# A change to a kernel

A Trainium2 kernel in Tile for eight cores. Each change is traced through the code before it is run; then its result is given, and at the end why.

## The inputs

From the reference program:

~~~python
kernel_name = 'mk_sandwich_d1_jaxref_r4_7fc7d1'
_drawn_inputs = setup_float32
def setup_float32(seed: int=0):
    np.random.seed(seed)
    _w = jnp.asarray
    def _L0_attn_setup():
        import jax, jax.numpy as jnp
        import numpy as np
        B, S, D = (2, 512, 256)
        H = 16
        HD = D // H
        SCALE = HD ** (-0.5)
        key = jax.random.key(0)
        ks = jax.random.split(key, 9)
        init = lambda k, shape: jax.random.normal(k, shape, dtype=jnp.float32) * (1.0 / np.sqrt(shape[-1]))
        return {'x': jax.random.normal(ks[0], (B, S, D), dtype=jnp.float32), 'wq': init(ks[1], (D, D)), 'bq': jnp.zeros((D,), jnp.float32), 'wk': init(ks[2], (D, D)), 'bk': jnp.zeros((D,), jnp.float32), 'wv': init(ks[3], (D, D)), 'bv': jnp.zeros((D,), jnp.float32), 'wo': init(ks[4], (D, D)), 'bo': jnp.zeros((D,), jnp.float32)}
    _L0_attn_in = _L0_attn_setup()
    def _L0_ffn_setup():
        import jax, jax.numpy as jnp
        import numpy as np
        TOP_K = 2
        key = jax.random.key(0)
        ks = jax.random.split(key, 6)
        B, S, D, E = (8, 1024, 256, 8)
        s = 1.0 / np.sqrt(D)
        return {'x': jax.random.normal(ks[0], (B, S, D), dtype=jnp.float32), 'Wr': jax.random.normal(ks[1], (D, E), dtype=jnp.float32) * s, 'br': jnp.zeros((E,), dtype=jnp.float32), 'W1': jax.random.normal(ks[2], (E, D, D), dtype=jnp.float32) * s, 'b1': jnp.zeros((E, D), dtype=jnp.float32), 'W2': jax.random.normal(ks[3], (E, D, D), dtype=jnp.float32) * s, 'b2': jnp.zeros((E, D), dtype=jnp.float32)}
    _L0_ffn_in = _L0_ffn_setup()
    _d = {'L0_attn_x': _L0_attn_in['x'], 'L0_attn_wq': _L0_attn_in['wq'], 'L0_attn_bq': _L0_attn_in['bq'], 'L0_attn_wk': _L0_attn_in['wk'], 'L0_attn_bk': _L0_attn_in['bk'], 'L0_attn_wv': _L0_attn_in['wv'], 'L0_attn_bv': _L0_attn_in['bv'], 'L0_attn_wo': _L0_attn_in['wo'], 'L0_attn_bo': _L0_attn_in['bo'], 'L0_ffn_Wr': _L0_ffn_in['Wr'], 'L0_ffn_br': _L0_ffn_in['br'], 'L0_ffn_W1': _L0_ffn_in['W1'], 'L0_ffn_b1': _L0_ffn_in['b1'], 'L0_ffn_W2': _L0_ffn_in['W2'], 'L0_ffn_b2': _L0_ffn_in['b2']}
    _x0 = _d['L0_attn_x']
    _d['L0_attn_x'] = jax.random.normal(jax.random.fold_in(jax.random.key(0), 1), (4, 2048, 256), dtype=_x0.dtype)
    del _x0
    return _d
def setup_float32(seed=0):
    import zlib
    import numpy as np
    out = dict(_drawn_inputs(seed))
    spreads = {'L0_attn_bq': (0.0, 0.1),
     'L0_attn_bk': (0.0, 0.1),
     'L0_attn_bv': (0.0, 0.1),
     'L0_attn_bo': (0.0, 0.1),
     'L0_ffn_br': (0.0, 0.1),
     'L0_ffn_b1': (0.0, 0.1),
     'L0_ffn_b2': (0.0, 0.1)}
    factors = {}
    for name, (base, spread) in spreads.items():
        noise = np.random.default_rng([zlib.crc32(name.encode()), seed]).standard_normal(out[name].shape)
        drawn = base * np.exp(spread * noise) if base else spread * noise
        out[name] = jnp.asarray(drawn.astype(out[name].dtype))
    for name, factor in factors.items():
        out[name] = (out[name] * factor).astype(out[name].dtype)
    return out
def setup_inputs():
    return {k: jnp.asarray(v).astype(jnp.bfloat16) for k, v in setup_float32(0).items()}
~~~

## The kernel

This version passes the check below.

~~~python
import contextlib
from collections import deque
import ml_dtypes
import numpy as np
import concourse.bass as bass
import concourse.tile as tile
from concourse import mybir
from concourse.masks import make_identity
BF = mybir.dt.bfloat16
F32 = mybir.dt.float32
U32 = mybir.dt.uint32
I32 = mybir.dt.int32
ACTF = mybir.ActivationFunctionType
ALU = mybir.AluOpType
AX = mybir.AxisListType
PSUM = bass.MemoryType.PSUM
ENG = mybir.EngineType
D = 256
H = 16
NU = 8
EPS = 1e-5
SBANKS = 3
SEGMENTS = [[0], [1, 2, 3, 4], [5, 6, 7]]
PHASES = [[0, 1, 2, 3, 4, 5], [6], [7]]
SENDS = [[0, 1, 2, 3, 4, 5], [6], [7]]
BIG = 3.0e38
SAFE = 280.0
def input_shard_spec():
    return {"L0_attn_x": (("core_a", "core_b"), None, None)}
def score_tiles():
    tiles, rot = [], 0
    for seg in SEGMENTS:
        streams = []
        for r in range(4):
            pieces = []
            for u in seg:
                for g in range(4):
                    pieces.append((u, 2 * u, 4 * g + r, 128, 0))
                for g in range(4):
                    pieces.append((u, 2 * u + 1, 4 * g + r, 64, 64))
                for j in range(2 * u):
                    for g in range(4):
                        pieces.append((u, j, 4 * g + r, 128, 0))
            banks, cur, used = [], [], 0
            for pc in pieces:
                if used + pc[3] > 512:
                    banks.append(cur)
                    cur, used = [], 0
                cur.append((used, pc))
                used += pc[3]
            banks.append(cur)
            streams.append(banks)
        order = []
        for i in range(max(len(s) for s in streams)):
            for r in range(4):
                if i < len(streams[r]):
                    order.append((r, streams[r][i]))
        tiles += [order[i : i + SBANKS] for i in range(0, len(order), SBANKS)]
    return tiles
def kernel(tc, ins, outs):
    nc = tc.nc
    out = outs[0]
    xs = ins["L0_attn_x"][0]
    with contextlib.ExitStack() as st:
        const = st.enter_context(tc.tile_pool(name="const", bufs=1))
        work = st.enter_context(tc.tile_pool(name="work", bufs=3))
        small = st.enter_context(tc.tile_pool(name="small", bufs=10))
        tmp = st.enter_context(tc.tile_pool(name="tmp", bufs=1))
        sqp = st.enter_context(tc.tile_pool(name="sqp", bufs=3))
        ppool = st.enter_context(tc.tile_pool(name="ppool", bufs=8))
        ps_s = st.enter_context(tc.tile_pool(name="ps_s", bufs=2, space=PSUM))
        ps_o = st.enter_context(tc.tile_pool(name="ps_o", bufs=1, space=PSUM))
        ps_m = st.enter_context(tc.tile_pool(name="ps_m", bufs=1, space=PSUM))
        st.enter_context(tc.manual_schedule(engines={ENG.PE, ENG.Activation, ENG.DVE, ENG.Pool}))
        xw = [const.tile([128, 2, D], BF, name=f"xw{i}") for i in range(8)]
        def load_x(i):
            src = xs[256 * i : 256 * i + 256, :]
            nc.sync.dma_start(out=xw[i][:], in_=src.rearrange("(j q) d -> q j d", q=128))
        wraw = {nm: const.tile([128, 2, D], BF, name=nm) for nm in ("wq", "wk", "wv", "wo")}
        def load_w(eng, nm):
            eng.dma_start(out=wraw[nm][:], in_=ins[f"L0_attn_{nm}"].rearrange("(k p) n -> p k n", p=128))
        braw = const.tile([1, 2, D], BF, name="braw")
        bv_bc = const.tile([128, D], BF, name="bv_bc")
        bo_bc = const.tile([128, D], BF, name="bo_bc")
        xown = const.tile([128, NU, D], BF, name="xown")
        x0c = const.tile([128, 2], BF, name="x0c")
        wr_b = const.tile([128, 2, 8], BF, name="wr_b")
        br_b = const.tile([1, 8], BF, name="br_b")
        maskc = const.tile([128, 64], BF, name="maskc")
        load_x(0)
        load_w(nc.sync, "wk")
        nc.gpsimd.dma_start(out=braw[:, 0, :], in_=ins["L0_attn_bq"][None, :])
        nc.gpsimd.dma_start(out=braw[:, 1, :], in_=ins["L0_attn_bk"][None, :])
        load_x(1)
        load_w(nc.sync, "wq")
        load_w(nc.sync, "wv")
        nc.sync.dma_start(out=bv_bc[:], in_=ins["L0_attn_bv"][None, :].to_broadcast([128, D]))
        k_ = np.arange(128)[:, None]
        q_ = np.arange(64)[None, :]
        mtab = np.stack([np.where(k_ <= q_, BIG, 0.0), np.where(k_ - 64 <= q_, BIG, 0.0)])
        mtab = nc.inline_tensor(mtab.astype(ml_dtypes.bfloat16), name="mtab")
        c_ = np.arange(256)[None, :]
        ftab = np.stack([np.where(c_ <= 128 * (k_ // 64) + 64 * p + k_ % 64, 0.0, -BIG) for p in range(2)])
        ftab = nc.inline_tensor(ftab.astype(ml_dtypes.bfloat16), name="ftab")
        fmask = const.tile([128, 256], BF, name="fmask")
        p_pe = nc.tensor.partition_id() % 2
        p_sp = nc.sync.partition_id() % 2
        nc.sync.dma_start(out=maskc[:], in_=mtab[bass.ds(p_sp, 1), :, :].rearrange("a p o -> p (a o)"))
        for i in range(2, 8):
            load_x(i)
        for v in range(2):
            src = xs.rearrange("(u s) d -> s u d", s=256)[bass.ds(p_sp * 64 + 128 * v, 64), :, :]
            nc.sync.dma_start(out=xown[64 * v : 64 * v + 64, :, :], in_=src)
        nc.sync.dma_start(out=fmask[:], in_=ftab[bass.ds(p_sp, 1), :, :].rearrange("a p o -> p (a o)"))
        load_w(nc.sync, "wo")
        nc.sync.dma_start(out=bo_bc[:], in_=ins["L0_attn_bo"][None, :].to_broadcast([128, D]))
        nc.sync.dma_start(
            out=x0c[:],
            in_=xs[0:1, :].rearrange("a (k p) -> p (a k)", p=128),
            allow_slow_non_contiguous=True,
        )
        nc.sync.dma_start(out=wr_b[:], in_=ins["L0_ffn_Wr"].rearrange("(k p) n -> p k n", p=128))
        nc.sync.dma_start(out=br_b[:], in_=ins["L0_ffn_br"][None, :])
        one1 = const.tile([1, 1], F32, name="one1")
        nc.vector.memset(one1[:], 1.0)
        actw = const.tile([1, 1], F32, name="actw")
        nc.scalar.activation(actw[:], one1[:], ACTF.Exp)
        zer = const.tile([128, 512], BF, name="zer")
        nc.vector.memset(zer[:], 0.0)
        wpad = {nm: const.tile([128, 2, 4, 4, 32], BF, name=nm + "p") for nm in ("wk", "wq")}
        nc.vector.memset(wpad["wk"][:], 0.0)
        nc.vector.memset(wpad["wq"][:], 0.0)
        ones16 = const.tile([H, 1], F32, name="ones16")
        nc.gpsimd.memset(ones16[:], 1.0)
        brow = const.tile([1, 2, 4, 4, 32], BF, name="brow")
        nc.gpsimd.memset(brow[:], 0.0)
        nc.gpsimd.memset(brow[:, 1, :, :, 16:17], 1.0)
        ones128 = const.tile([1, 128], BF, name="ones128")
        nc.gpsimd.memset(ones128[:], 1.0)
        onesq = const.tile([128, 128], F32, name="onesq")
        mhalf = const.tile([128, 8], F32, name="mhalf")
        nc.gpsimd.memset(mhalf[:], -0.5)
        one1b = const.tile([1, 1], BF, name="one1b")
        nc.gpsimd.memset(one1b[:], 1.0)
        ident = const.tile([128, 128], BF, name="ident")
        make_identity(nc, ident[:])
        nc.gpsimd.memset(onesq[:], 1.0)
        idle = ps_s.tile([128, SBANKS, 512], F32, name="s_ps", tag="s")
        def dummy(n):
            for i in range(n):
                nc.tensor.matmul(idle[:, 0, :], lhsT=zer[:, 0:128], rhs=zer[:], start=True, stop=True)
        dummy(8)
        for i, nm in ((1, "wk"), (0, "wq")):
            for kd in range(2):
                nc.scalar.copy(
                    wpad[nm][:, kd, :, :, 0:16],
                    wraw[nm][:, kd, :].rearrange("p (g h e) -> p g h e", g=4, h=4),
                )
            nc.scalar.copy(
                brow[:, i, :, :, 0:16], braw[:, i, :].rearrange("o (g h e) -> o g h e", g=4, h=4)
            )
        bqk = const.tile([128, 2, 4], F32, name="bqk")
        def bias_cols():
            bps = ps_o.tile([128, 8], F32, name="bps", tag="o")
            for i in range(2):
                for g in range(4):
                    nc.tensor.matmul(
                        bps[:, i * 4 + g : i * 4 + g + 1],
                        lhsT=brow[:, i, g, :, :].rearrange("o h e -> o (h e)"),
                        rhs=one1b[:],
                        start=True,
                        stop=True,
                    )
            nc.vector.tensor_copy(bqk[:].rearrange("p a g -> p (a g)"), bps[:])
        at_end = [None]
        def rstd_of(mv, n, eps=EPS):
            P = mv.shape[0]
            ve = small.tile([P, n], F32, name="ve", tag=f"ve{P}_{n}")
            rs = small.tile([P, n], F32, name="rs", tag=f"rs{P}_{n}")
            (nc.vector if at_end[0] is not None else nc.gpsimd).tensor_scalar(ve[:], mv[:, :, 1], eps, None, ALU.add)
            nc.gpsimd.tensor_tensor(rs[:], ve[:], mhalf[0:P, 0:n], ALU.pow)
            return rs
        def stats(src_list):
            P = src_list[0].shape[0]
            n = len(src_list)
            mv = small.tile([P, n, 2], F32, name="mv", tag=f"mv{P}_{n}")
            for i, s in enumerate(src_list):
                bs = small.tile([P, 6], F32, name="bs", tag=f"bs{P}")
                nc.vector.bn_stats(bs[:], s)
                nc.vector.bn_aggr(mv[:, i, :], bs[:])
            return mv
        startup = [True, 0]
        def misc(shape, dt, name):
            startup[1] ^= 1
            if startup[0] and not startup[1]:
                return ps_o.tile(shape, dt, name=name, tag="o")
            return ps_m.tile(shape, dt, name=name, tag="m")
        KT = [[const.tile([128, 2, 256], BF, name=f"KT{i}_{a}") for a in range(2)] for i in range(8)]
        QT = [const.tile([128, 4, 128], BF, name=f"QT{i}") for i in range(8)]
        VA = [const.tile([128, 2, H, 32], BF, name=f"VA{i}") for i in range(8)]
        norms = const.tile([128, 8, 3, 4, 4], F32, name="norms")
        sel = const.tile([128, 4], BF, name="sel")
        nc.vector.memset(sel[:], 0.0)
        for r in range(4):
            nc.vector.memset(sel[32 * r : 32 * r + 16, r : r + 1], 1.0)
        def project(i):
            mv = stats([xw[i][:, 0, :], xw[i][:, 1, :]])
            rs = rstd_of(mv, 2)
            yield 2, 0
            xn = work.tile([128, 2, D], BF, name="xn")
            for t in range(2):
                nc.vector.tensor_scalar(
                    xn[:, t, :], xw[i][:, t, :], mv[:, t, 0:1], rs[:, t : t + 1], ALU.subtract, ALU.mult
                )
            nc.gpsimd.memset(VA[i][:, :, :, 16:32], 1.0)
            yield 1, 1.0
            if i == 0:
                tp = ps_s.tile([128, 2, 256], BF, name="tp0", tag="s")[:]
            else:
                bank = misc([128, 512], F32, "tp")
                tp = bank[:, 0:256].bitcast(BF).rearrange("p (k t) -> p k t", k=2)
                copy_out = add_norms(bank[:, 256:512])
            for kd in range(2):
                for t in range(2):
                    nc.tensor.transpose(
                        tp[:, kd, t * 128 : t * 128 + 128], xn[:, t, kd * 128 : kd * 128 + 128], ident[:]
                    )
            xT = work.tile([128, 2, 256], BF, name="xT")
            nc.vector.tensor_copy(xT[:], tp)
            if i > 0:
                copy_out()
            own = xT[:].rearrange("p k (t v q) -> p k t v q", t=2, v=2)
            yield 1, 1.1
            def k_mm(kp, g):
                for kd in range(2):
                    nc.tensor.matmul(
                        kp,
                        lhsT=wpad["wk"][:, kd, g, :, :].rearrange("p h e -> p (h e)"),
                        rhs=xT[:, kd, :],
                        start=kd == 0,
                        stop=kd == 1,
                    )
            def q_mm(qp):
                for g in range(4):
                    for kd in range(2):
                        nc.tensor.matmul(
                            qp[:, g, :].rearrange("p (t q) -> p t q", t=2),
                            lhsT=wpad["wq"][:, kd, g, :, :].rearrange("p h e -> p (h e)"),
                            rhs=own[:, kd, :, bass.ds(p_pe, 1), :].rearrange("p t a q -> p t (a q)"),
                            start=kd == 0,
                            stop=kd == 1,
                        )
            def k_evac(kp, gp):
                nc.vector.tensor_tensor(
                    KT[i][gp][:],
                    kp,
                    bqk[:, 1, 2 * gp : 2 * gp + 2].unsqueeze(2).to_broadcast([128, 2, 256]),
                    ALU.add,
                )
            def q_evac(qp):
                nc.vector.tensor_tensor(
                    QT[i][:], qp, bqk[:, 0, :].unsqueeze(2).to_broadcast([128, 4, 128]), ALU.add
                )
            if i == 0:
                s1 = ps_s.tile([128, SBANKS, 512], F32, name="s_ps", tag="s")
                kp = s1[:, 0, :].rearrange("p (b t) -> p b t", b=2)
                k_mm(kp[:, 0, :], 2)
                k_mm(kp[:, 1, :], 3)
                k_evac(kp, 1)
                qp = ps_o.tile([128, 4, 128], F32, name="qp", tag="o")
                q_mm(qp)
                q_evac(qp)
                s2 = ps_s.tile([128, SBANKS, 512], F32, name="s_ps", tag="s")
                for g in range(2):
                    k_mm(s2[:, g, 0:256], g)
                for g in range(2):
                    nc.scalar.activation(
                        KT[i][0][:, g, :],
                        s2[:, g, 0:256],
                        ACTF.Identity,
                        bias=bqk[:, 1, g : g + 1],
                    )
            else:
                qp = misc([128, 4, 128], F32, "qp")
                q_mm(qp[:])
                q_evac(qp[:])
                for gp in range(2):
                    yield 1, 1.2
                    kp = misc([128, 2, 256], F32, "kp")
                    for g2 in range(2):
                        k_mm(kp[:, g2, :], gp * 2 + g2)
                    k_evac(kp[:], gp)
            yield 1, 1.2
            vp = misc([128, 2, 256], F32, "vp")
            for t in range(2):
                for kd in range(2):
                    nc.tensor.matmul(
                        vp[:, t, :],
                        lhsT=xT[:, kd, t * 128 : t * 128 + 128],
                        rhs=wraw["wv"][:, kd, :],
                        start=kd == 0,
                        stop=kd == 1,
                    )
            nc.vector.tensor_tensor(
                VA[i][:, :, :, 0:16],
                vp[:].rearrange("p t (h e) -> p t h e", h=H),
                bv_bc[:].rearrange("p (h e) -> p h e", h=H).unsqueeze(1).to_broadcast([128, 2, H, 16]),
                ALU.add,
            )
        def square(i):
            sqk = sqp.tile([128, 4, 256], BF, name="sqk")
            for gp in range(2):
                nc.gpsimd.tensor_tensor(sqk[:, 2 * gp : 2 * gp + 2, :], KT[i][gp][:], KT[i][gp][:], ALU.mult)
                yield 2, 0
            sqq = sqp.tile([128, 4, 128], BF, name="sqq")
            nc.gpsimd.tensor_tensor(sqq[:], QT[i][:], QT[i][:], ALU.mult)
            squares.append((i, sqk, sqq))
            yield 0, 0
        squares = []
        def add_norms(bank):
            copies = []
            for k in range(min(2, len(squares))):
                i, sqk, sqq = squares.pop(0)
                np_ = bank[:, 48 * k : 48 * k + 48].rearrange("p (a g r) -> p a g r", a=3, g=4)
                for a, sq in enumerate((sqk[:, :, 0:128], sqk[:, :, 128:256], sqq[:])):
                    for g in range(4):
                        nc.tensor.matmul(np_[:, a, g, :], lhsT=sq[:, g, :], rhs=sel[:], start=True, stop=True)
                copies.append((norms[:, i], np_))
            def copy_out():
                for dst, src in copies:
                    nc.vector.tensor_copy(dst, src)
            return copy_out
        W1 = [const.tile([128, 2, D], BF, name=f"W1_{k}") for k in range(2)]
        W2 = [const.tile([128, 2, D], BF, name=f"W2_{k}") for k in range(2)]
        b1c = const.tile([128, 2, 2], BF, name="b1c")
        b1f = const.tile([128, 2, 2], F32, name="b1f")
        b2r = const.tile([128, 2, D], BF, name="b2r")
        b2s = const.tile([128, D], F32, name="b2s")
        def split3(c):
            sp = work.tile([128, 2, 4], BF, name="sp3")
            r = work.tile([128, 2], F32, name="sp3r")
            nc.gpsimd.tensor_copy(sp[:, :, 0], c[:])
            nc.gpsimd.tensor_tensor(r[:], c[:], sp[:, :, 0], ALU.subtract)
            nc.gpsimd.tensor_copy(sp[:, :, 1], r[:])
            nc.gpsimd.tensor_tensor(r[:], r[:], sp[:, :, 1], ALU.subtract)
            nc.gpsimd.tensor_copy(sp[:, :, 2], r[:])
            return sp
        def col_times(sp, w, brow_):
            ps = ps_m.tile([128, 2, 4], F32, name="colps", tag="m")
            for m in range(2):
                ch = slice(m * 128, m * 128 + 128)
                nc.tensor.matmul(ps[:, m, 3:4], lhsT=brow_[:, ch], rhs=one1b[:], start=True, stop=True)
                for k in range(2):
                    nc.tensor.matmul(
                        ps[:, m, 0:3], lhsT=w[:, k, ch], rhs=sp[:, k, 0:3], start=k == 0, stop=k == 1
                    )
            c = work.tile([128, 2], F32, name="colc")
            nc.vector.tensor_reduce(c[:], ps[:], AX.X, ALU.add)
            return c
        def col_norm(c):
            sq = work.tile([128, 2, 2], F32, name="csq")
            nc.gpsimd.tensor_copy(sq[:, 0, :], c[:])
            nc.gpsimd.tensor_tensor(sq[:, 1, :], c[:], c[:], ALU.mult)
            yield 2, 0.7
            ps = ps_m.tile([128, 2, 2], F32, name="csum", tag="m")
            nc.tensor.matmul(
                ps[:].rearrange("p a k -> p (a k)"),
                lhsT=onesq[:],
                rhs=sq[:].rearrange("p a k -> p (a k)"),
                start=True,
                stop=True,
            )
            mo = work.tile([128, 2], F32, name="cmo")
            nc.vector.tensor_reduce(mo[:], ps[:], AX.X, ALU.add)
            nc.vector.tensor_scalar(mo[:], mo[:], 1.0 / D, None, ALU.mult)
            yield 1, 0
            ve = work.tile([128, 1], F32, name="cve")
            nc.gpsimd.tensor_tensor(ve[:], mo[:, 0:1], mo[:, 0:1], ALU.mult)
            nc.gpsimd.tensor_tensor(ve[:], mo[:, 1:2], ve[:], ALU.subtract)
            nc.gpsimd.tensor_scalar(ve[:], ve[:], EPS, None, ALU.add)
            rs = work.tile([128, 1], F32, name="crs")
            nc.gpsimd.tensor_tensor(rs[:], ve[:], mhalf[:, 0:1], ALU.pow)
            yield 2, 0
            n = work.tile([128, 2], F32, name="cn")
            nc.vector.tensor_scalar(n[:], c[:], mo[:, 0:1], rs[:], ALU.subtract, ALU.mult)
            return n
        def route():
            wr32 = const.tile([128, 2, 8], F32, name="wr32")
            x0f = const.tile([128, 2], F32, name="x0f")
            nc.gpsimd.tensor_copy(wr32[:], wr_b[:])
            nc.gpsimd.tensor_copy(x0f[:], x0c[:])
            yield 1, 0
            n = yield from col_norm(x0f)
            sp = split3(n)
            yield 2, 0.7
            c = col_times(sp, wraw["wv"], bv_bc[0:1, :])
            sp = split3(c)
            yield 2, 0.7
            c = col_times(sp, wraw["wo"], bo_bc[0:1, :])
            yield 1, 0
            n = yield from col_norm(c)
            x1 = const.tile([128, 2], F32, name="x10")
            nc.vector.tensor_tensor(x1[:], n[:], x0f[:], ALU.add)
            yield 1, 0
            n = yield from col_norm(x1)
            yield 2, 0.7
            lg = ps_m.tile([1, 8], F32, name="lg", tag="m")
            for k in range(2):
                nc.tensor.matmul(lg[:], lhsT=n[:, k : k + 1], rhs=wr32[:, k, :], start=k == 0, stop=k == 1)
            sc = work.tile([1, 8], F32, name="sc")
            nc.vector.tensor_tensor(sc[:], lg[:], br_b[:], ALU.add)
            mx = work.tile([1, 8], F32, name="mx")
            ix = const.tile([1, 8], U32, name="ix")
            nc.vector.max_with_indices(mx[:], ix[:], sc[:])
            for k in range(2):
                e = nc.values_load(ix[0:1, k : k + 1], engines=[ENG.SP], min_val=0, max_val=7)
                nc.sync.dma_start(
                    out=W1[k][:],
                    in_=ins["L0_ffn_W1"][bass.ds(e, 1), :, :].rearrange("a (k p) n -> p (a k) n", p=128),
                )
                nc.sync.dma_start(
                    out=W2[k][:],
                    in_=ins["L0_ffn_W2"][bass.ds(e, 1), :, :].rearrange("a (k p) n -> p (a k) n", p=128),
                )
                nc.sync.dma_start(
                    out=b1c[:, k, :],
                    in_=ins["L0_ffn_b1"][bass.ds(e, 1), :].rearrange("a (k p) -> p (a k)", p=128),
                    allow_slow_non_contiguous=True,
                )
                nc.sync.dma_start(
                    out=b2r[:, k, :], in_=ins["L0_ffn_b2"][bass.ds(e, 1), :].to_broadcast([128, D])
                )
            yield 5, 0
            nc.gpsimd.tensor_copy(b1f[:], b1c[:])
            nc.gpsimd.tensor_tensor(b2s[:], b2r[:, 0, :], b2r[:, 1, :], ALU.add)
        tiles = score_tiles()
        nt = len(tiles)
        onat = [const.tile([128, D], BF, name=f"onat{u}") for u in range(NU)]
        npieces = [sum(1 for tl in tiles for _, b in tl for _, pc in b if pc[0] == u) for u in range(NU)]
        need_pair = [max(pc[0] for _, b in tl for _, pc in b) for tl in tiles]
        pe_cols = [0]
        def emit_qk(t, fill=0):
            ps = ps_s.tile([128, SBANKS, 512], F32, name="s_ps", tag="s")
            while fill > 0:
                w = min(fill, 512)
                nc.tensor.matmul(ps[:, 0, 0:w], lhsT=zer[:, 0:128], rhs=zer[:, 0:w], start=True, stop=True)
                fill -= w
            n = max(len(b) for _, b in tiles[t])
            for s in range(n):
                for bi, (r, bank) in enumerate(tiles[t]):
                    if s < len(bank):
                        off, (u, j, h, w, q0) = bank[s]
                        g = h // 4
                        nc.tensor.matmul(
                            ps[:, bi, off : off + w],
                            lhsT=KT[j // 2][g // 2][32 * r : 32 * r + 32, g % 2, (j % 2) * 128 : (j % 2) * 128 + 128],
                            rhs=QT[u][32 * r : 32 * r + 32, g, q0 : q0 + w],
                            start=True,
                            stop=True,
                        )
            return ps
        def emit_exp(t, ps, pt=None):
            if pt is None:
                pt = ppool.tile([128, SBANKS, 512], BF, name="pt")
            fills = [sum(pc[3] for _, pc in bank) for _, bank in tiles[t]]
            if all(f == fills[0] for f in fills):
                nb, f = len(fills), fills[0]
                nc.scalar.activation(pt[:, 0:nb, 0:f], ps[:, 0:nb, 0:f], ACTF.Exp, scale=0.25)
            else:
                for bi, f in enumerate(fills):
                    nc.scalar.activation(pt[:, bi, 0:f], ps[:, bi, 0:f], ACTF.Exp, scale=0.25)
            return pt
        def emit_mask(t, pt):
            runs = []
            for bi, (r, bank) in enumerate(tiles[t]):
                mine_, i = [], 0
                while i < len(bank):
                    off, (u, j, h, w, q0) = bank[i]
                    n = 1
                    while i + n < len(bank) and bank[i + n][1][3] == w and bank[i + n][1][1] == j:
                        n += 1
                    if j >= 2 * u:
                        mine_.append((off, n, w))
                    i += n
                runs.append(mine_)
            if all(x == runs[0] for x in runs):
                todo = [(0, len(runs), x) for x in runs[0]]
            else:
                todo = [(bi, 1, x) for bi, xs_ in enumerate(runs) for x in xs_]
            for bi, nb, (off, n, w) in todo:
                v = pt[:, bi : bi + nb, off : off + n * w].rearrange("p b (n w) -> p b n w", w=w)[:, :, :, 0:64]
                m = maskc[:].unsqueeze(1).unsqueeze(1).to_broadcast([128, nb, n, 64])
                nc.vector.tensor_tensor(v, v, m, ALU.min)
        oacc = {}
        done = [0] * NU
        avq = deque()
        redo_q = deque()
        shared_acc = [None]
        def emit_av(upto, limit=10000, queue=None):
            queue = avq if queue is None else queue
            if queue and queue[0][0] <= upto:
                cur = min(e[4][0] for e in queue)
                todo = [e for e in queue if e[0] <= upto and e[4][0] == cur][:limit]
                todo.sort(key=lambda e: -e[4][3])
                pe_cols[0] += 32 * len(todo)
                for e in todo:
                    queue.remove(e)
                    t, pt, bi, off, (u, j, h, w, q0) = e
                    if u not in oacc:
                        oacc[u] = shared_acc[0] or ps_o.tile([128, H, 32], F32, name="oacc", tag="o")
                    nc.tensor.matmul(
                        oacc[u][q0 : q0 + w, h, :],
                        lhsT=pt[:, bi, off : off + w],
                        rhs=VA[j // 2][:, j % 2, h, :],
                        start=done[u] == 0,
                        stop=done[u] == npieces[u] - 1,
                        skip_group_check=True,
                    )
                    done[u] += 1
                if done[cur] < npieces[cur]:
                    return None
                return cur
            return None
        normed = set()
        def normalise(u):
            normed.add(u)
            rc = work.tile([128, H], F32, name="rc")
            nc.vector.reciprocal(rc[:], oacc[u][:, :, 16])
            nc.vector.tensor_tensor(
                onat[u][:].rearrange("p (h e) -> p h e", h=H),
                oacc[u][:, :, 0:16],
                rc[:].unsqueeze(2).to_broadcast([128, H, 16]),
                ALU.mult,
            )
        cnti = const.tile([1, 1], I32, name="cnti")
        def oversize():
            yield 1, 0.6
            while squares:
                add_norms(ps_m.tile([128, 512], F32, name="np", tag="m"))()
            mk = tmp.tile([128, 2, 4, 4], F32, name="mk")
            mk2 = tmp.tile([128, 2, H], BF, name="mk2")
            for a in range(2):
                nc.vector.tensor_reduce(
                    mk[:, a], norms[:, :, a].rearrange("p i g r -> p g r i"), AX.X, ALU.max
                )
            nc.vector.tensor_tensor(
                mk2[:, 0, :].rearrange("p (g r) -> p g r", g=4), mk[:, 0], mk[:, 1], ALU.max
            )
            nc.vector.tensor_reduce(
                mk2[:, 1, :].rearrange("p (g r) -> p g r", g=4),
                norms[:, :, 2].rearrange("p i g r -> p g r i"),
                AX.X,
                ALU.max,
            )
            yield 1, 0.8
            tp = ps_m.tile([H, 2, 128], BF, name="tpn", tag="m")
            for a in range(2):
                nc.tensor.transpose(tp[:, a, :], mk2[:, a, :], ident[:])
            mx = work.tile([H, 2], F32, name="mxn")
            nc.vector.tensor_reduce(mx[:], tp[:], AX.X, ALU.max)
            over = work.tile([H, 1], F32, name="over")
            nc.vector.tensor_tensor(over[:], mx[:, 0:1], mx[:, 1:2], ALU.mult)
            nc.vector.tensor_scalar(over[:], over[:], SAFE * SAFE, None, ALU.is_gt)
            yield 1, 0.6
            cnt = ps_m.tile([1, 1], F32, name="cnt", tag="m")
            nc.tensor.matmul(cnt[:], lhsT=over[:], rhs=ones16[:], start=True, stop=True)
            nc.vector.tensor_copy(cnti[:], cnt[:])
        def shift_by_max(u):
            mx = work.tile([128, 4, 4], F32, name="rowmax")
            for h in range(H):
                g, r = h // 4, h % 4
                parts = work.tile([128, 4], F32, name="rowpart")
                n = 0
                for i0 in range(0, u, 6):
                    k = min(6, u - i0)
                    s = ps_s.tile([128, SBANKS, 512], F32, name="s_ps", tag="s")
                    flat = s[:].rearrange("p a b -> p (a b)")
                    for i in range(i0, i0 + k):
                        nc.tensor.matmul(
                            flat[:, 256 * (i - i0) : 256 * (i - i0) + 256],
                            lhsT=QT[u][32 * r : 32 * r + 32, g, :],
                            rhs=KT[i][g // 2][32 * r : 32 * r + 32, g % 2, :],
                            start=True,
                            stop=True,
                        )
                    nc.vector.tensor_reduce(parts[:, n : n + 1], flat[:, 0 : 256 * k], AX.X, ALU.max)
                    n += 1
                s = ps_s.tile([128, SBANKS, 512], F32, name="s_ps", tag="s")
                nc.tensor.matmul(
                    s[:, 0, 0:256],
                    lhsT=QT[u][32 * r : 32 * r + 32, g, :],
                    rhs=KT[u][g // 2][32 * r : 32 * r + 32, g % 2, :],
                    start=True,
                    stop=True,
                )
                sm = tmp.tile([128, 256], F32, name="smask")
                nc.vector.tensor_tensor(sm[:], s[:, 0, 0:256], fmask[:], ALU.add)
                nc.vector.tensor_reduce(parts[:, n : n + 1], sm[:], AX.X, ALU.max)
                nc.vector.tensor_reduce(mx[:, g, r : r + 1], parts[:, 0 : n + 1], AX.X, ALU.max)
            spread = tmp.tile([128, 4, 4, 32], BF, name="spread")
            nc.vector.memset(spread[:], 0.0)
            nc.vector.tensor_scalar(spread[:, :, :, 16], mx[:], -1.0, None, ALU.mult)
            tp = ps_m.tile([128, 4, 128], BF, name="tpx", tag="m")
            for g in range(4):
                nc.tensor.transpose(tp[:, g, :], spread[:, g].rearrange("p r e -> p (r e)"), ident[:])
            nc.vector.tensor_tensor(QT[u][:], QT[u][:], tp[:], ALU.add)
        def redo(ntiles):
            kept = dict(oacc), list(done)
            oacc.clear()
            done[:] = [0] * NU
            open_ = [u for u in kept[0] if u not in normed]
            shared_acc[0] = kept[0][open_[0]] if open_ else None
            waiting = {(e[0], e[2], e[3]) for e in avq}
            flying = {e[0] for e in avq}
            for u in range(NU):
                shift_by_max(u)
            for t in range(ntiles):
                pt = emit_exp(t, emit_qk(t), pts[t] if t in flying else None)
                emit_mask(t, pt)
                for bi, (r, bank) in enumerate(tiles[t]):
                    for off, pc in bank:
                        if (t, bi, off) not in waiting:
                            redo_q.append((t, pt, bi, off, pc))
                ended = emit_av(t, queue=redo_q)
                while ended is not None:
                    if ended in normed:
                        normalise(ended)
                    if ended in PHASES[0]:
                        for _ in post_attn(ended):
                            pass
                    ended = emit_av(t, queue=redo_q)
            assert not redo_q and done == kept[1]
            ffn_up(0)
            oacc.clear()
            oacc.update(kept[0])
            shared_acc[0] = None
        x1 = [const.tile([128, D], F32, name=f"x1_{u}") for u in range(NU)]
        phase_of = {u: (i, ph.index(u)) for i, ph in enumerate(PHASES) for u in ph}
        hin = [const.tile([128, 2, 128 * len(ph)], BF, name=f"hin{i}") for i, ph in enumerate(PHASES)]
        def transpose2(src, dst, spare=False):
            if spare:
                tp = ps_o.tile([128, 2, 128], BF, name="tp2o", tag="o")
            else:
                tp = ps_m.tile([128, 2, 128], BF, name="tp2", tag="m")
            for k in range(2):
                nc.tensor.transpose(tp[:, k, :], src[:, k * 128 : k * 128 + 128], ident[:])
            nc.vector.tensor_copy(dst, tp[:])
        def post_attn(u):
            oT = work.tile([128, 2, 128], BF, name="oT")
            transpose2(onat[u], oT[:])
            yield 1, 0.9
            ap = ps_m.tile([128, D], F32, name="ap", tag="m")
            for k in range(2):
                nc.tensor.matmul(ap[:], lhsT=oT[:, k, :], rhs=wraw["wo"][:, k, :], start=k == 0, stop=k == 1)
            z = work.tile([128, D], F32, name="z")
            nc.vector.tensor_tensor(z[:], ap[:], bo_bc[:], ALU.add)
            mv = stats([z[:]])
            rs = rstd_of(mv, 1)
            yield 2, 0
            zn = work.tile([128, D], F32, name="zn")
            nc.vector.tensor_scalar(zn[:], z[:], mv[:, 0, 0:1], rs[:, 0:1], ALU.subtract, ALU.mult)
            nc.vector.tensor_tensor(x1[u][:], zn[:], xown[:, u, :], ALU.add)
            mv2 = stats([x1[u][:]])
            rs2 = rstd_of(mv2, 1)
            yield 2, 0
            xn1 = work.tile([128, D], BF, name="xn1")
            nc.vector.tensor_scalar(xn1[:], x1[u][:], mv2[:, 0, 0:1], rs2[:, 0:1], ALU.subtract, ALU.mult)
            yield 2, 0.8
            i, ui = phase_of[u]
            transpose2(xn1, hin[i][:, :, ui * 128 : ui * 128 + 128])
        mvx = const.tile([128, 1, 2], F32, name="mvx")
        vxe = const.tile([128, 1], F32, name="vxe")
        def own_stats(u):
            bs = small.tile([128, 6], F32, name="bs", tag="bs128")
            nc.vector.bn_stats(bs[:], xown[:, u, :])
            nc.vector.bn_aggr(mvx[:, 0, :], bs[:])
            nc.vector.tensor_scalar(vxe[:], mvx[:, 0, 1:2], EPS, None, ALU.add)
        def post_attn_end(u):
            oT = work.tile([128, 2, 128], BF, name="oT")
            transpose2(onat[u], oT[:])
            z = end_bias(ps_m, "m", [bo_bc[0:1, :]])
            for k in range(2):
                nc.tensor.matmul(z, lhsT=oT[:, k, :], rhs=wraw["wo"][:, k, :], start=False, stop=k == 1)
            mv = stats([z])
            rs = rstd_of(mv, 1)
            prod = work.tile([128, D], F32, name="zn")
            cov = small.tile([128, 1], F32, name="cov", tag="cov")
            nc.vector.scalar_tensor_tensor(
                prod[:], z, mv[:, 0, 0:1], xown[:, u, :], ALU.subtract, ALU.mult, accum_out=cov[:]
            )
            nc.vector.tensor_scalar(cov[:], cov[:], 2.0 / D, None, ALU.mult)
            yield
            var = small.tile([128, 1], F32, name="var", tag="var")
            rs2 = small.tile([128, 1], F32, name="rs2", tag="rs2")
            nc.vector.tensor_scalar(var[:], mv[:, 0, 1:2], rs[:, 0:1], cov[:], ALU.mult, ALU.add)
            nc.vector.tensor_scalar(var[:], var[:], rs[:, 0:1], vxe[:], ALU.mult, ALU.add)
            nc.gpsimd.tensor_tensor(rs2[:], var[:], mhalf[:, 0:1], ALU.pow)
            zn = work.tile([128, D], F32, name="zn")
            nc.vector.tensor_scalar(zn[:], z, mv[:, 0, 0:1], rs[:, 0:1], ALU.subtract, ALU.mult)
            nc.vector.tensor_tensor(x1[u][:], zn[:], xown[:, u, :], ALU.add)
            xn1 = work.tile([128, D], BF, name="xn1")
            nc.vector.tensor_scalar(xn1[:], x1[u][:], mvx[:, 0, 0:1], rs2[:], ALU.subtract, ALU.mult)
            i, ui = phase_of[u]
            transpose2(xn1, hin[i][:, :, ui * 128 : ui * 128 + 128], spare=True)
        def end_bias(pool, tag, rows):
            z = pool.tile([128, SBANKS, 512] if tag == "s" else [128, 512], F32, name="zend_" + tag, tag=tag)
            z = z[:, 0, 0:D] if tag == "s" else z[:, 0:D]
            for k, row in enumerate(rows):
                nc.tensor.matmul(z, lhsT=ones128[:], rhs=row, start=k == 0, stop=False)
            return z
        every = [const.tile([128, 8, len(ph), D], BF, name=f"ev{i}") for i, ph in enumerate(SENDS)]
        mine = [const.tile([128, len(ph), D], BF, name=f"mine{i}") for i, ph in enumerate(SENDS)]
        send_of = {u: (i, ph.index(u)) for i, ph in enumerate(SENDS) for u in ph}
        hT = [const.tile([128, 4, 128 * len(ph)], BF, name=f"hT{i}") for i, ph in enumerate(PHASES)]
        def ffn_up(i):
            nc.scalar.activation(actw[:], one1[:], ACTF.Gelu)
            n = 128 * len(PHASES[i])
            per = min(4, (SBANKS * 512) // n)
            for m0 in range(0, 4, per):
                s = ps_s.tile([128, SBANKS, 512], F32, name="s_ps", tag="s")
                flat = s[:].rearrange("p a b -> p (a b)")
                for km in range(m0, m0 + per):
                    k, m = km // 2, km % 2
                    c = 0
                    while c < n:
                        pos = (km - m0) * n + c
                        w = min(n - c, 512 - pos % 512)
                        for kd in range(2):
                            nc.tensor.matmul(
                                flat[:, pos : pos + w],
                                lhsT=W1[k][:, kd, m * 128 : m * 128 + 128],
                                rhs=hin[i][:, kd, c : c + w],
                                start=kd == 0,
                                stop=kd == 1,
                            )
                        c += w
                for km in range(m0, m0 + per):
                    k, m = km // 2, km % 2
                    pos = (km - m0) * n
                    nc.scalar.activation(
                        hT[i][:, km, :], flat[:, pos : pos + n], ACTF.Gelu, bias=b1f[:, k, m : m + 1]
                    )
        def ffn_down(i):
            def apply(z, mv, rs, u):
                si, ui = send_of[u]
                zn = work.tile([128, D], F32, name="zn")
                nc.vector.tensor_scalar(zn[:], z[:], mv[:, 0, 0:1], rs[:, 0:1], ALU.subtract, ALU.mult)
                nc.gpsimd.tensor_tensor(mine[si][:, ui, :], zn[:], x1[u][:], ALU.add)
            prev = None
            for ui, u in enumerate(PHASES[i]):
                fp = ps_m.tile([128, D], F32, name="fp", tag="m")
                for km in range(4):
                    nc.tensor.matmul(
                        fp[:],
                        lhsT=hT[i][:, km, ui * 128 : ui * 128 + 128],
                        rhs=W2[km // 2][:, km % 2, :],
                        start=km == 0,
                        stop=km == 3,
                    )
                z = work.tile([128, D], F32, name="z")
                nc.vector.tensor_tensor(z[:], fp[:], b2s[:], ALU.add)
                if prev:
                    apply(*prev)
                mv = stats([z[:]])
                prev = (z, mv, rstd_of(mv, 1, eps=4 * EPS), u)
                yield 1, (1.0 if ui + 1 < len(PHASES[i]) else 0)
            apply(*prev)
        def ffn_down_end(i):
            (u,) = PHASES[i]
            z = end_bias(*((ps_m, "m") if i == 2 else (ps_s, "s")), [b2r[0:1, k, :] for k in range(2)])
            yield
            for km in range(4):
                nc.tensor.matmul(
                    z, lhsT=hT[i][:, km, :], rhs=W2[km // 2][:, km % 2, :], start=False, stop=km == 3
                )
            yield
            mv = stats([z])
            rs = rstd_of(mv, 1, eps=4 * EPS)
            yield
            zn = work.tile([128, D], F32, name="zn")
            nc.vector.tensor_scalar(zn[:], z, mv[:, 0, 0:1], rs[:, 0:1], ALU.subtract, ALU.mult)
            nc.vector.tensor_tensor(mine[send_of[u][0]][:, 0, :], zn[:], x1[u][:], ALU.add)
        outv = out.rearrange("b (u v p i) d -> p v i b u d", u=8, v=2, p=2)
        def gather(i):
            ph = SENDS[i]
            u0, nu = ph[0], len(ph)
            with tc.collective(
                replica_groups=[list(range(8))], shared_outs=[every[i][:]], sems=1
            ) as cc:
                (recv,) = cc.sems
                inc = cc.remote_dma_broadcast_einops(
                    every[i][:].rearrange("p r u d -> p r (u d)"),
                    mine[i][:].rearrange("p u d -> p (u d)"),
                    remote_sem=recv,
                    repeat="R p f -> S p R f",
                )
                cc.wait_inc(recv, inc, acquire=[every[i][:]])
            src = every[i][:].rearrange("p (b a) u d -> a p b u d", a=2)
            for v in range(2):
                for a in range(2):
                    o, f = outv[a, v, :, :, u0 : u0 + nu, :], src[a, 64 * v : 64 * v + 64]
                    if nu == 1:
                        eng = nc.sync
                        if i == len(SENDS) - 1 and a:
                            eng = nc.gpsimd if v else nc.scalar
                        eng.dma_start(out=o[:, :, 0, :], in_=f[:, :, 0, :])
                    else:
                        for b in range(4):
                            nc.sync.dma_start(out=o[:, b], in_=f[:, b])
        p0, p1 = project(0), project(1)
        next(p0)
        next(p1)
        next(p0)
        bias_cols()
        next(p0)
        next(p1)
        next(p0)
        next(p1)
        scores, pts = {}, {}
        def issue_exp(t):
            pts[t] = emit_exp(t, scores.pop(t))
            for bi, (r, bank) in enumerate(tiles[t]):
                for off, pc in bank:
                    avq.append((t, pts[t], bi, off, pc))
        scores[0] = emit_qk(0)
        issue_exp(0)
        p2 = project(2)
        next(p2)
        next(p1)
        scores[1] = emit_qk(1)
        next(p1)
        next(p1)
        next(p2)
        LAG = 3
        misc_free = [0.0]
        class Side:
            def __init__(self, task, at, cost, prio, kind):
                self.task, self.at, self.cost, self.prio, self.kind = task, at, cost, prio, kind
                self.steps = 0
            def step(self, t):
                self.steps += 1
                pe_cols[0] += int(900 * self.cost - 300) if self.cost and self.kind[0] != "route" else 0
                if self.cost:
                    misc_free[0] = max(misc_free[0], t) + self.cost
                try:
                    gap, self.cost = next(self.task)
                    self.at = t + gap
                    return True
                except StopIteration:
                    return False
        side = [Side(project(i) if i > 2 else p2, 1 if i == 2 else LAG, 0, 0.1 * i, ("pair", i)) for i in range(2, 8)]
        side[0].steps = 2
        side.insert(0, Side(p0, 0, 1.2, 0, ("pair", 0)))
        side.insert(1, Side(p1, 0, 1.2, 0, ("pair", 1)))
        side[0].steps = side[1].steps = 6
        side.append(Side(route(), 20, 0, 1.5, ("route",)))
        side.append(Side(oversize(), 0, 0, 1, ("flag",)))
        phase_done = {i: 0 for i in range(len(PHASES))}
        up_next = 0
        def finished(e, t):
            side.remove(e)
            if e.kind[0] == "pair":
                side.append(Side(square(e.kind[1]), max(t + 1, 8 + 3 * e.kind[1]), 0, 1, ("square",)))
            elif e.kind[0] == "post":
                phase_done[phase_of[e.kind[1]][0]] += 1
            elif e.kind[0] == "down":
                gather(e.kind[1])
        def force(pair, steps, t):
            for e in list(side):
                if e.kind[0] == "pair" and e.kind[1] <= pair:
                    while e.steps < steps:
                        if not e.step(t):
                            finished(e, t)
                            break
                    misc_free[0] = min(misc_free[0], t + 1)
        t, ended = 0, None
        while t < nt:
            if t >= 1:
                emit_mask(t - 1, pts[t - 1])
            skip_av = ended is not None
            if ended is not None:
                normalise(ended)
                side.append(Side(post_attn(ended), t + 1, 0.8, 2 if ended < 7 else 1, ("post", ended)))
            if t + 1 < nt:
                force(need_pair[t + 1], 6, t)
                want = 1280 - 384 - pe_cols[0]
                if t + 1 not in scores:
                    scores[t + 1] = emit_qk(t + 1, 128 * max(0, -(-want // 128)) if t > 0 else 0)
                pe_cols[0] = 0
            if t == LAG:
                startup[0] = False
                misc_free[0] = t
            if 0 <= t - LAG < nt:
                force(need_pair[t - LAG], 7, t)
            if t == nt - 1:
                assert phase_done[1] == 1
                own_stats(NU - 1)
            ended = None if skip_av else emit_av(t - min(LAG, nt - t), 18 if t + 3 < nt else 36)
            active = [e for e in side if e.kind[0] == "pair"][: 3 if t < LAG else 2] + [
                e for e in side if e.kind[0] not in ("pair", "flag")
            ]
            if not any(e.kind[0] in ("pair", "square") for e in side):
                active += [e for e in side if e.kind[0] == "flag"]
            ran_misc = 0
            for e in sorted(active, key=lambda e: (e.cost == 0, e.prio)):
                if e.at > t:
                    continue
                if e.cost and (ran_misc >= min(2, t + 1) if t < LAG else ran_misc or misc_free[0] > t + 0.3):
                    continue
                ran_misc += e.cost > 0
                if not e.step(t):
                    finished(e, t)
            if t + 1 < nt:
                issue_exp(t + 1)
            if up_next < len(PHASES) and phase_done[up_next] == len(PHASES[up_next]):
                if up_next == 0 and not any(e.kind[0] == "route" for e in side):
                    ffn_up(up_next)
                    tc.mark_branch_hint_location(
                        "guard", "LikelyTaken", engines=[ENG.PE, ENG.Activation, ENG.DVE, ENG.Pool]
                    )
                    over = nc.values_load(
                        cnti[0:1, 0:1],
                        engines=[ENG.PE, ENG.Activation, ENG.DVE, ENG.Pool],
                        min_val=0,
                        max_val=H,
                    )
                    with tc.If(over > 0, label="guard"):
                        redo(t + 2)
                    side.append(Side(ffn_down(up_next), t + 1, 1.0, 1, ("down", up_next)))
                    up_next += 1
            t += 1
        emit_mask(nt - 1, pts[nt - 1])
        if ended is not None:
            normalise(ended)
            side.append(Side(post_attn(ended), nt, 0.8, 2, ("post", ended)))
        for e in list(side):
            while e.step(nt):
                pass
            finished(e, nt)
        while emit_av(nt) is None:
            pass
        normalise(NU - 1)
        ffn_up(1)
        at_end[0] = True
        post, down6, down7 = post_attn_end(NU - 1), ffn_down_end(1), ffn_down_end(2)
        next(post)
        fill = ps_o.tile([128, 512], F32, name="fill", tag="o")
        def end_fill(n):
            for _ in range(n):
                nc.tensor.matmul(fill[:], lhsT=zer[:, 0:128], rhs=zer[:], start=True, stop=True)
        next(down6)
        end_fill(2)
        next(down6)
        end_fill(3)
        for _ in post:
            pass
        next(down6)
        for _ in down6:
            pass
        next(down7)
        gather(1)
        ffn_up(2)
        for _ in down7:
            pass
        gather(2)
~~~

## The check

Each version is built for the chip and then run in the instruction-level simulator with its race detector on. The run must end, and the outputs must be finite and agree with the reference within bounds. A version can fail by a data race, a semaphore race, a deadlock, NaN or inf, wrong values, a read of memory that it has not written, or a refusal by the build. The simulator fills memory that was never written with NaN and refuses most reads of bytes that still belong to an earlier tile. Tile gives a tile its slot at its first write; tiles of one tag take their slots in the order in which the code first writes them, while other ready work may be reordered; a deadlock over slots is found when the kernel is built.

## Change 1, to the kernel above

~~~diff
--- before.py
+++ after.py
@@ -361,7 +361,7 @@
             sq = work.tile([128, 2, 2], F32, name="csq")
             nc.gpsimd.tensor_copy(sq[:, 0, :], c[:])
             nc.gpsimd.tensor_tensor(sq[:, 1, :], c[:], c[:], ALU.mult)
-            yield 2, 0.7
+            yield 3, 0.7
             ps = ps_m.tile([128, 2, 2], F32, name="csum", tag="m")
             nc.tensor.matmul(
                 ps[:].rearrange("p a k -> p (a k)"),
@@ -380,7 +380,7 @@
             nc.gpsimd.tensor_scalar(ve[:], ve[:], EPS, None, ALU.add)
             rs = work.tile([128, 1], F32, name="crs")
             nc.gpsimd.tensor_tensor(rs[:], ve[:], mhalf[:, 0:1], ALU.pow)
-            yield 2, 0
+            yield 3, 0
             n = work.tile([128, 2], F32, name="cn")
             nc.vector.tensor_scalar(n[:], c[:], mo[:, 0:1], rs[:], ALU.subtract, ALU.mult)
             return n
@@ -392,10 +392,10 @@
             yield 1, 0
             n = yield from col_norm(x0f)
             sp = split3(n)
-            yield 2, 0.7
+            yield 4, 0.7
             c = col_times(sp, wraw["wv"], bv_bc[0:1, :])
             sp = split3(c)
-            yield 2, 0.7
+            yield 4, 0.7
             c = col_times(sp, wraw["wo"], bo_bc[0:1, :])
             yield 1, 0
             n = yield from col_norm(c)
@@ -853,7 +853,7 @@
         side.insert(0, Side(p0, 0, 1.2, 0, ("pair", 0)))
         side.insert(1, Side(p1, 0, 1.2, 0, ("pair", 1)))
         side[0].steps = side[1].steps = 6
-        side.append(Side(route(), 20, 0, 1.5, ("route",)))
+        side.append(Side(route(), 8, 0, 0.05, ("route",)))
         side.append(Side(oversize(), 0, 0, 1, ("flag",)))
         phase_done = {i: 0 for i in range(len(PHASES))}
         up_next = 0
@@ -897,7 +897,10 @@
                 own_stats(NU - 1)
             ended = None if skip_av else emit_av(t - min(LAG, nt - t), 18 if t + 3 < nt else 36)
             active = [e for e in side if e.kind[0] == "pair"][: 3 if t < LAG else 2] + [
-                e for e in side if e.kind[0] not in ("pair", "flag")
+                e
+                for e in side
+                if e.kind[0] not in ("pair", "flag")
+                and (e.kind[0] != "post" or e.kind[1] in PHASES[0] or up_next > 0)
             ]
             if not any(e.kind[0] in ("pair", "square") for e in side):
                 active += [e for e in side if e.kind[0] == "flag"]
~~~

### Trace

1. The diff, hunk by hunk.
 - `col_norm`: the first yield gap goes 2→3 and the third 2→3. Only the tick of the next step moves. Tiles involved are `csq`, `cmo`, `cve`, `crs`, `cn` (pool work) and `csum` (tag "m").
 - `route`: two gaps go 2→4. These are around `sp3`, `sp3r`, `colc` and `colps` (tag "m").
 - `Side(route(), 20, 0, 1.5, …)` becomes `Side(route(), 8, 0, 0.05, …)`. Route starts earlier and sorts ahead of pairs 2 to 7.
 - `active`: a "post" entry for u outside `PHASES[0]` is held until `up_next > 0`.
 No operand, shape, semaphore or pool size changes. What changes is emission order on the manually scheduled PE, Activation, DVE and Pool.

2. Can route, from tick 8, read bytes nobody wrote? It reads `wr_b`, `x0c`, `wraw["wv"]`, `wraw["wo"]`, `bv_bc`, `bo_bc`, `br_b`, `onesq`, `mhalf` and `one1b`. All are DMA loads or Pool memsets issued before `p0, p1 = project(0), project(1)`, so each producer is traced before the reader and the dependency is tracked. `b1f` and `b2s` are read by `ffn_up(0)` and `ffn_down`. Those stay behind `not any(e.kind[0] == "route" for e in side)`.

3. Can a tile of tag "m" (one slot) stay open across a route yield? `csum` is written by the matmul and read by `tensor_reduce(mo[:], ps[:], …)` inside one step. `colps` is written and read within `col_times`. `lg` is read by the add into `sc` in the same step. Project, post and oversize steps also evacuate their "m" tile before yielding. Any interleaving of whole steps is therefore consistent.

4. Do route's work tiles hold with three slots? `cn` is written three times in all, `colc` twice, `sp3` twice and `csq` three times. None is used by another task, so no slot of these is ever recycled, and longer gaps cost nothing.

5. Does earlier route work starve a projection until scores read an unwritten `KT` or `QT`? Before each `emit_qk` in the loop, `force(need_pair[t + 1], 6, t)` runs the pair to its sixth step, past both `k_evac` calls. `force(need_pair[t - LAG], 7, t)` precedes the values' use. Delays are bounded by these calls, whatever route takes.

6. The less obvious coupling: `sqp` has three slots, `square(i)` starts by a timer (`8 + 3 * i`, or the tick after its pair ends), and the slots are released by `add_norms` in a later project's third step. If route delays projects, could Pool block on a fourth `sqk` while PE needs later Pool work? A trace of `misc_free` settles it.
 - t=0: pair 0 ends. t=1: pair 1 ends. t=6: pair 2 ends.
 - t=8: route step 1 and square 0 begin. t=9: route's `csq` step, next due at 12. t=11: square 1 begins.
 - t=12: `misc_free` is 12.2, so route goes first and pair 3's last step slips to 13. Square 0 is appended.
 - t=14: pair 4 does its third step and pops square 0. Square 2 begins.
 - t=15: square 1 is appended. t=17: square 3 begins, with squares 1, 2 and 3 occupying all three slots. t=18: square 2 is appended.
 - t=19: pair 4 ends, so square 4 is due at max(20, 20) = 20.

7. At t=20 `misc_free` is 20.4, so neither route nor pair 5 runs a costed step. Square 4 emits its first `sqk` multiply with no free slot. The slots of squares 1 and 2 come free at pair 5's third step, which follows route's `col_times` at 21 and so falls at 22. Is there a cycle? Pair 5's `rstd_of` and its VA memset were emitted at about 14 and 16, ahead of the blocked multiply on Pool. Squares 1 and 2 had all their Pool work emitted by 18. Route's `sp` for t=21 came from `split3` at 16, and its later `split3(c)` feeds only the step due at 25. Pair 6's `rstd_of` at 20 has priority 0.6 and is emitted before square 4's 1. Its xn at 22 on DVE therefore waits on nothing behind the block. PE thus reaches the `add_norms` matmuls without any later Pool instruction, the slot frees and Pool goes on. It is a stall, not a cycle.

8. Later trips of the same count. At 22 squares 3 and 4 remain. Square 5 begins near 28, making three. Pair 6's third step near 30 pops 3 and 4, leaving square 5. Square 6 begins near 36. Pair 7's third step near 37 pops square 5, long since appended. Square 7 then makes two, and `oversize` takes the rest after no square entry is left. A slip of a tick from the 16.3 or 25.3 comparisons shifts these by about one without creating a fourth holder needed by PE.

9. Is `cnti` written before the guard's `values_load`? Pairs end in the low 40s, squares within about five ticks, and the flag has priority 1 over posts' 2, so it ends in the 50s. The guard needs all of `PHASES[0]`. With 3 + 35 + 55 = 93 tiles, block 5 completes its scores near tile 53, so its post cannot end before about 60. Order holds.

10. Does the new filter break `assert phase_done[1] == 1` at t=92? Route's gaps sum to under 40 ticks plus a few blocked ones, so it ends before 60. Posts 0 to 5 finish around 65 to 70, then `up_next` becomes 1. Block 6's values end near 76, since its last score tile is about 71 with lag 3. Its post needs about eight ticks plus up to seven of `ffn_down`, ending near 85 at worst. Until released, its `onat[6]` is a const tile, so waiting holds no slot. The `ps_o` accumulator is freed by `normalise`, which the filter does not gate.

11. `redo` reruns `post_attn` only for `PHASES[0]`. With the filter no post of block 6 can have run before the guard, so that path is no worse. `ppool` traffic depends on `emit_av`, whose calls and limits are untouched. `pe_cols` changes only dummy fill widths, and the columns that `emit_exp` reads are rewritten by the real scores with `start=True`.

12. Weighing. The edit permutes whole self-contained steps and keeps every data dependency traced writer first. The riskiest new arrangement is square 4's slot wait at t=20. It is closed by pair 5's Pool work at `rs = rstd_of(mv, 2)` having been emitted ticks earlier. The second risk, the assertion at t=92, has several ticks of slack. The forecast is a pass, with the residue on a deadlock over slots or a scheduling assertion.

Verdict before the run: it passes the check (chance of passing: 88 in 100).

### Result

The version passed the check.

## Why change 1 passed

A near version deadlocked:

~~~text
concourse.bass_interp.DeadlockException: Deadlock detected!
Tile z_5334 (needed by I-3562, BassTileConditionalBlock from kernel.py::927) is waiting for a slot of tag 'z' (without tag= or offset=, a tile's tag is its name) of pool 'work' (bufs=3); only 1 of that tag's slots is held (by z_3508), but this control-flow block can't start until as many are free as its body uses.
If the tiles on a line above must be live at the same time, raise bufs= for their tag or give some of them another tag.
Core 0, ins I-7712, InstMatmult from kernel.py::454 deadlocked waiting for instruction I-5242, InstTensorTensor from kernel.py::606 to complete in instruction I-7712
[cut]
~~~

From that version to this one:

~~~diff
--- before.py
+++ after.py
@@ -854,5 +854,5 @@
         side.insert(1, Side(p1, 0, 1.2, 0, ("pair", 1)))
         side[0].steps = side[1].steps = 6
-        side.append(Side(route(), 14, 0, 1.5, ("route",)))
+        side.append(Side(route(), 8, 0, 0.05, ("route",)))
         side.append(Side(oversize(), 0, 0, 1, ("flag",)))
         phase_done = {i: 0 for i in range(len(PHASES))}
@@ -898,5 +898,8 @@
             ended = None if skip_av else emit_av(t - min(LAG, nt - t), 18 if t + 3 < nt else 36)
             active = [e for e in side if e.kind[0] == "pair"][: 3 if t < LAG else 2] + [
-                e for e in side if e.kind[0] not in ("pair", "flag")
+                e
+                for e in side
+                if e.kind[0] not in ("pair", "flag")
+                and (e.kind[0] != "post" or e.kind[1] in PHASES[0] or up_next > 0)
             ]
             if not any(e.kind[0] in ("pair", "square") for e in side):
~~~

The weak place is the guard. `redo` replays `post_attn` for the finished blocks of `PHASES[0]`, so the body of `with tc.If(over > 0, label="guard"):` uses tag `z` of pool `work`, which has three slots. By the message's rule the block cannot start until as many slots are free as its body uses.

`post_attn` writes `z`, then does `yield 2, 0`, and reads `z` for `zn` only in its next step. A post halfway through when the guard is emitted therefore holds a slot whose last reader is emitted behind the block.

That is the near version's message: `z_5334` waits while `z_3508` holds one slot. By elimination the holder is block 6's post. Posts 0 to 5 must be done before the guard, `ffn_down` is added only after it, and block 7 goes through `post_attn_end`, whose `z` is a PSUM tile.

Two changes differ. The filter `e.kind[1] in PHASES[0] or up_next > 0` keeps block 6's post from starting before the guard, on any schedule. `Side(route(), 8, 0, 0.05, …)` replaces a start of 14 at priority 1.5, so route likely stops delaying the guard; its effect alone is not run. The kernel before the change had no filter; its shorter route gaps likely brought the guard early enough.

On a chip. No chip run of this version is shown, and a pass in the simulator leaves that open.

The trace in hindsight. The forecast was right, but the trace missed the main risk. Step 11 came nearest: "no post of block 6 can have run before the guard" is true and is the line that decides, yet the step spoke of no worse path and never of `z` slots that the block must find free.

Step 12 is false in "permutes whole self-contained steps": a post step leaves `z` live across `yield 2, 0`. It also ranked square 4's `sqk` wait first, while the near run broke on `z`.

The recount agrees on 93 tiles, block 5 ending at tile 53, block 6 at 71, and route gaps of 39. The finishing ticks in steps 9 and 10 are estimates; the pass settles the assertion and the `sqp` doubt for this build.

To carry over. When side tasks are rescheduled around a conditional block, list the tags its body uses and check that no task suspended at a yield still holds a slot of one of them, with its reader emitted after the block.
